# A change to a kernel

A Trainium2 kernel in raw Bass. Each change is traced through the code before it is run; then its result is given, and at the end why.

## The inputs

From the reference program:

~~~python
kernel_name = 'mk_gnn_ffn_d2_gnn_r8_d0b781'
~~~

The reference program's inputs, by name, type and shape:

~~~text
x: float32 [2500, 256]
src: int32 [80000]
dst: int32 [80000]
edge_type_8: int32 [80000]
L0_gnn_basis: float32 [4, 256, 256]
L0_gnn_comp: float32 [8, 4]
L0_gnn_loop_weight: float32 [256, 256]
L0_gnn_bias_param: float32 [256]
L0_ffn_attention_mask: float32 [8, 1, 1, 512]
L0_ffn_wr: float32 [256, 1]
L0_ffn_br: float32 [1]
L0_ffn_w1: float32 [256, 1024]
L0_ffn_b1: float32 [1024]
L0_ffn_w2: float32 [1024, 256]
L0_ffn_b2: float32 [256]
L1_gnn_g0: float32 [256]
L1_gnn_b0: float32 [256]
L1_gnn_W1a: float32 [256, 256]
L1_gnn_b1a: float32 [256]
L1_gnn_g1: float32 [256]
L1_gnn_bt1: float32 [256]
L1_gnn_W1b: float32 [256, 256]
L1_gnn_b1b: float32 [256]
L1_gnn_W2a: float32 [256, 256]
L1_gnn_b2a: float32 [256]
L1_gnn_g2: float32 [256]
L1_gnn_bt2: float32 [256]
L1_gnn_W2b: float32 [256, 256]
L1_gnn_b2b: float32 [256]
L1_ffn_sW1: float32 [256, 256]
L1_ffn_sb1: float32 [256]
L1_ffn_sW2: float32 [256, 128]
L1_ffn_sb2: float32 [128]
L1_ffn_sW3: float32 [128, 256]
L1_ffn_sb3: float32 [256]
L1_ffn_eW1: float32 [4, 256, 128]
L1_ffn_eb1: float32 [4, 128]
L1_ffn_eW2: float32 [4, 128, 64]
L1_ffn_eb2: float32 [4, 64]
L1_ffn_eW3: float32 [4, 64, 256]
L1_ffn_eb3: float32 [4, 256]
L1_ffn_gW: float32 [256, 4]
L1_ffn_gb: float32 [4]
~~~

## The kernel

This version passes the check below. Parts that the changes do not touch are left out, as marked.

~~~python
from contextlib import ExitStack
import concourse.bass as bass
from concourse import mybir
F32 = mybir.dt.float32
BF16 = mybir.dt.bfloat16
I32 = mybir.dt.int32
U16 = mybir.dt.uint16
ALU = mybir.AluOpType
ACT = mybir.ActivationFunctionType
AX = mybir.AxisListType.X
P = 128
N = 2500
D = 256
KD = D // P
E = 80000
TP = 125
NT = N // TP
TG = 4
G = NT // TG
GN = TP * TG
CH = E // P
CJ = CH // TP
U = 4
PRE = U
PAD = PRE + CH + 3 * U
R = 8
NB = 4
H = 1024
HM = H // P
KEEP = 1249
EPS = 1e-5
NE = 4
EH1, EH2 = 128, 64
FAR = 4096.0
PARTS = 3
EXACT = 254.0
AB_ACT, AB_DVE = (0, 2, 4), (1, 3)
AB = 5
TB = 8
M3 = ((7, 5, 6), (2, 3, 4))
BLOCKS = [(0, 8), (8, 16), (16, 20)]
class Count:
    def __init__(self, sem):
        self.sem, self.base, self.k, self.reg, self.per = sem, 0, 0, None, 0
    def step(self, ins):
        ins.then_inc(self.sem, 1)
        self.k += 1
        return self.at(self.k)
    def at(self, k):
        return self.base + k if self.reg is None else self.reg * self.per + (self.base + k)
    def enter(self, reg, per):
        self.base, self.k, self.reg, self.per = self.base + self.k, 0, reg, per
    def leave(self, trips):
        assert self.k == self.per, (self.k, self.per)
        self.base, self.k, self.reg = self.base + trips * self.per, 0, None
def gnn_ffn_kernel(nc, a, out, h_table, x_table):
    with ExitStack() as ctx:
        def sb(name, shape, dt=F32):
            return ctx.enter_context(nc.sbuf_tensor(name, shape, dt))
        def sem(name):
            return ctx.enter_context(nc.semaphore(name))
        bank = [ctx.enter_context(nc.psum_tensor(f"bank{i}", [P, 512], F32)) for i in range(8)]
        bank16 = [b[:, :].bitcast(BF16) for b in bank]
        class Area:
            def __init__(self, name, words):
                self.t, self.words, self.n = sb(name, [P, words]), words, 0
            def take(self, words, parts=P, dt=None):
                v = self.t[0:parts, self.n:self.n + words]
                self.n += words
                assert self.n <= self.words, (self.n, self.words)
                return v if dt is None else v.bitcast(dt)
            def anew(self, at=0):
                self.n = at
                return self
        NH = N // 2
        X = sb("X", [TP, NT, D])
# ... lines 77 to 80 left out
        ident = sb("ident", [P, P])
        ident16 = sb("ident16", [P, P], BF16)
        ones = sb("ones", [P, P])
# ... lines 84 to 88 left out
        tile_lo = sb("tile_lo", [NT, 1])
        tile_hi = sb("tile_hi", [NT, 1])
        earlier = sb("earlier", [TP, TG * NE * NE])
        src_of = sb("src_of", [P, PAD], I32)
        dst_of = sb("dst_of", [P, PAD])
        rng = sb("rng", [1, 3 * NT], I32)
# ... lines 95 to 108 left out
        comp_bc = sb("comp_bc", [P, R * NB])
# ... lines 110 to 112 left out
        cmax = sb("cmax", [TP, 2, CJ])
        lohi = sb("lohi", [NT, 2])
# ... lines 115 to 123 left out
        W0 = adj.take(KD * (R + 1) * D).rearrange("p (k n) -> p k n", k=KD)
        basis = adj.take(NB * KD * D).rearrange("p (b k o) -> p b k o", b=NB, k=KD)
        hst = adj.take(2 * R * D, TP).rearrange("p (u n) -> p u n", u=2)
        pT0 = adj.take(KD * GN).rearrange("p (k n) -> p k n", k=KD)
        edge_i = adj.take(3 * CJ * P, TP, I32).rearrange("p (a n) -> p a n", a=3)
        edge_f = adj.take(3 * CJ * P, TP).rearrange("p (a n) -> p a n", a=3)
        spread = adj.take(2 * CH, TP).rearrange("p (a n) -> p a n", a=2)
        near = adj.take(CH, NT)
        chunk_no = adj.take(CH, NT)
        bias_row = adj.take(D, 1)
        lo_row = adj.take(2 * NT, 1)
# ... lines 135 to 142 left out
        hrow_of = mid.take(PAD, P, I32)
        agg = low.anew().take(NT * D, TP).rearrange("p (t d) -> p t d", t=NT)
        AT = adj.anew().take(NT * NH, TP, BF16).rearrange("p (t n) -> p t n", t=NT)
        at_flat = adj.anew().take(NT * NH, TP, BF16)
        XT = rows.anew().take(KD * N).rearrange("p (k n) -> p k n", k=KD)
        mid.anew()
        WB = mid.take(N)
# ... lines 150 to 158 left out
        Y = rows.anew().take(NT * D, TP).rearrange("p (t d) -> p t d", t=NT)
        Ys = mid.anew().take(PARTS * NT * D // 2, TP, BF16).rearrange("p (t s d) -> p t s d", s=PARTS, t=NT)
        ZT = mid.anew(mid.words - KD * N).take(KD * N).rearrange("p (g k n) -> p g k n", g=G, k=KD)
# ... lines 162 to 186 left out
        sb3_row, gb_row = adj.take(D, 1), adj.take(NE, 1)
        small = adj.take(8 * TG * NE, TP).rearrange("p (i n) -> p i n", i=8)
        pair = adj.take(2 * TG * NE * NE, TP).rearrange("p (i n) -> p i n", i=2)
        ld_edges, ld_x, ld_w0 = sem("ld_edges"), sem("ld_x"), sem("ld_w0")
        ld_small, ld_ffn, ld_gin, ld_moe = sem("ld_small"), sem("ld_ffn"), sem("ld_gin"), sem("ld_moe")
        consts = sem("consts")
        dve_order = sem("dve_order")
        dve_passed, sp_passed, pool_passed = sem("dve_passed"), sem("sp_passed"), sem("pool_passed")
        edges_f, edges_t, edges_ev = sem("edges_f"), sem("edges_t"), sem("edges_ev")
        spread_ok, spread_bc, lohi_ok, lohi_t, rng_ok = (sem(n) for n in (
            "spread_ok", "spread_bc", "lohi_ok", "lohi_t", "rng_ok"))
        ln_var, ln_rstd, ln_nrm, ln_t, ln_ev, ln_kept = (sem(n) for n in (
            "ln_var", "ln_rstd", "ln_nrm", "ln_t", "ln_ev", "ln_kept"))
        w0_ok, h_mm, h_act, h_dve, hst_free, h_stored, table_ok = (sem(n) for n in (
            "w0_ok", "h_mm", "h_act", "h_dve", "hst_free", "h_stored", "table_ok"))
        hst_dma = [sem(f"hst_dma{i}") for i in range(2)]
        used, hot, slot_ok = sem("used"), sem("hot"), sem("slot_ok")
# ... lines 204 to 220 left out
        LN = {"stage0": 0, "stage1": 1, "stage2": 2, "stage3": 3}
        @block.sync
        def _(sp):
            def node_dma(dst, src, lo, hi, s):
                sp.dma_start(dst(0, lo), src(0, lo)).then_inc(s, 16)
                sp.dma_start(dst(lo, hi), src(lo, hi)).then_inc(s, 16)
            for i, name in enumerate(("src", "edge_type_8", "dst")):
                v = a[name].rearrange("(p n) -> p n", p=TP)
                node_dma(lambda l, h: edge_i[l:h, i, :], lambda l, h: v[l:h, :], 112, TP, ld_edges)
            xv = a["x"].rearrange("(t p) d -> p t d", p=TP)
            node_dma(lambda l, h: X[l:h, :, :], lambda l, h: xv[l:h, :, :], 112, TP, ld_x)
            sp.dma_start(basis, a["L0_gnn_basis"].rearrange("b (k p) o -> p b k o", p=P)).then_inc(ld_w0, 16)
            sp.dma_start(W0[:, :, R * D:(R + 1) * D],
                         a["L0_gnn_loop_weight"].rearrange("(k p) o -> p k o", p=P)).then_inc(ld_w0, 16)
            sp.dma_start(comp_bc[:, :], a["L0_gnn_comp"].rearrange("r b -> (r b)").partition_broadcast(P)).then_inc(ld_w0, 16)
            sp.dma_start(bias_row, a["L0_gnn_bias_param"].unsqueeze(0)).then_inc(ld_w0, 16)
            hv = h_table.rearrange("(t p r) o -> t p (r o)", p=TP, r=R)
            with sp.Fori(0, NT // 2) as g:
                for u in range(2):
# ... lines 240 to 243 left out
                    for lo, hi in ((0, 112), (112, TP)):
                        sp.dma_start(hv[bass.ds(g * 2 + u, 1), lo:hi, :].rearrange("a p n -> (a p) n"),
                                     hst[lo:hi, u, :]).then_inc(hst_dma[u], 16)
                    sp.wait_ge(hst_dma[u], g * 32 + 32)
                    sp.sem_inc(hst_free, 1)
# ... lines 249 to 251 left out
            sp.dma_start(w2, a["L0_ffn_w2"].rearrange("(k p) n -> p k n", p=P)).then_inc(ld_ffn, 16)
            sp.dma_start(b2_row, a["L0_ffn_b2"].unsqueeze(0)).then_inc(ld_ffn, 16)
            sp.wait_ge(f2e, 4 + NT)
            for i, name in enumerate(("L1_gnn_W1a", "L1_gnn_W1b", "L1_gnn_W2a", "L1_gnn_W2b")):
# ... lines 256 to 318 left out
            def col(dst, name, **kw):
                pool.dma_start(dst, a[name].rearrange("(m p) -> p m", **kw)).then_inc(ld_small, 16)
# ... lines 321 to 330 left out
            def ln_root(g, ln):
                pool.wait_ge(ln_var, g + (ln * G + 1))
                pool.tensor_tensor(rstd[:, bass.ds(g * TG, TG)], veps[:, :], half[0:TP, 0:TG], ALU.pow).then_inc(ln_rstd, 1)
# ... lines 334 to 385 left out
        def _(dve):
            order = Count(dve_order)
            def link(ins):
                dve.wait_ge(dve_order, order.step(ins))
            dve.wait_ge(ld_edges, 96)
            order.step(nc.vector.tensor_copy(edge_f[:, 0, :], edge_i[:, 0, :]))
            order.step(nc.vector.tensor_copy(edge_f[:, 1, :], edge_i[:, 1, :]))
            link(nc.vector.tensor_copy(edge_f[:, 2, :], edge_i[:, 2, :]))
            nc.vector.scalar_tensor_tensor(out=edge_f[:, 1, :], in0=edge_f[:, 0, :], scalar=float(R),
                                           in1=edge_f[:, 1, :], op0=ALU.mult, op1=ALU.add).then_inc(edges_f, 1)
            targets = edge_f[:, 2, :].rearrange("p (j e) -> p j e", j=CJ)
            order.step(nc.vector.tensor_reduce(cmax[:, 0, :], targets, AX, ALU.max))
            link(nc.vector.tensor_reduce(cmax[:, 1, :], targets, AX, ALU.min))
            dve.wait_ge(consts, 17)
            order.step(nc.vector.tensor_copy(ident16[:, :], ident[:, :]))
            for i in range(2):
                nc.vector.tensor_tensor(
                    spread[:, i, :].rearrange("p (q j) -> p q j", j=CJ),
                    ident[0:TP, 0:TP].unsqueeze(2).to_broadcast([TP, TP, CJ]),
                    cmax[:, i, :].unsqueeze(1).to_broadcast([TP, TP, CJ]), ALU.mult).then_inc(spread_ok, 1)
            for i, dst in enumerate((src_of, hrow_of, dst_of)):
                dve.wait_ge(edges_t, i + 1)
                v = dst[:, PRE:PRE + CH].rearrange("p (q j) -> p j q", j=CJ)
                nc.vector.tensor_copy(v[:, 0:4, :], bank[2 * i][:, 0:4 * TP].rearrange("p (j q) -> p j q", j=4)).then_inc(edges_ev, 1)
                nc.vector.tensor_copy(v[:, 4, :], bank[2 * i + 1][:, 0:TP]).then_inc(edges_ev, 1)
            for i, (limit, op, far, red) in enumerate(((tile_lo, ALU.is_lt, FAR, ALU.min), (tile_hi, ALU.is_ge, -FAR, ALU.max))):
                dve.wait_ge(spread_bc, i + 1)
                for b, lo, hi in ((0, 0, 512), (1, 512, CH)):
                    src = bank[(6, 0)[i] + b][0:NT, 0:hi - lo]
                    link(nc.vector.tensor_scalar(near[:, lo:hi], src, limit[:, :], far, op, ALU.mult))
                link(nc.vector.tensor_tensor(near[:, 0:CH], near[:, 0:CH], chunk_no, ALU.add))
                link(nc.vector.tensor_reduce(lohi[:, i:i + 1], near[:, 0:CH], AX, red))
            link(nc.vector.tensor_scalar(lohi[:, 0:1], lohi[:, 0:1], float(CH - 1), None, ALU.min))
            link(nc.vector.tensor_tensor(lohi[:, 1:2], lohi[:, 1:2], lohi[:, 0:1], ALU.max))
            link(nc.vector.tensor_scalar(lohi[:, 1:2], lohi[:, 1:2], 1.0, None, ALU.add))
            nc.vector.scalar_tensor_tensor(out=lohi[:, 1:2], in0=lohi[:, 0:1], scalar=float(2 * U + 1), in1=lohi[:, 1:2],
                                           op0=ALU.add, op1=ALU.max).then_inc(lohi_ok, 1)
            dve.wait_ge(lohi_t, 1)
            dve.wait_ge(edges_ev, 6)
            link(nc.vector.tensor_copy(lo_row, bank[2][0:1, 0:2 * NT]))
            firsts, ends, skips = (rng[:, i * NT:(i + 1) * NT] for i in range(3))
            link(nc.vector.tensor_tensor(skips, lo_row[:, 0:NT], lo_row[:, NT:2 * NT], ALU.subtract))
            link(nc.vector.tensor_scalar(skips, skips, U - 1, None, ALU.bitwise_and))
            order.step(nc.vector.tensor_scalar(ends, lo_row[:, NT:2 * NT], float(PRE), None, ALU.add))
            link(nc.vector.tensor_scalar(firsts, lo_row[:, 0:NT], float(PRE), None, ALU.add))
            nc.vector.tensor_tensor(firsts, firsts, skips, ALU.subtract).then_inc(rng_ok, 1)
            dve.wait_ge(ld_w0, 64)
            for b in range(NB):
                for r in range(R):
                    w = W0[:, :, r * D:(r + 1) * D]
                    c = comp_bc[:, r * NB + b:r * NB + b + 1]
                    if b == 0:
                        order.step(nc.vector.tensor_scalar(w, basis[:, b, :, :], c, None, ALU.mult))
                    else:
                        dve.wait_ge(dve_order, order.at(order.k - R + 1))
                        order.step(nc.vector.scalar_tensor_tensor(out=w, in0=basis[:, b, :, :], scalar=c, in1=w,
                                                                  op0=ALU.mult, op1=ALU.add))
            dve.wait_ge(dve_order, order.at(order.k))
            dve.sem_inc(w0_ok, 1)
            def mean_of(g, j):
                return means[:, bass.ds(g * TG + j, 1)]
            def layernorm(g, ln):
                for j in range(TG):
                    s = order.step(nc.vector.bn_stats(stats[:, j, :], X[:, bass.ds(g * TG + j, 1), :].rearrange("p a d -> p (a d)")))
                dve.wait_ge(dve_order, s)
                dve.sem_inc(dve_passed, 1)
                for j in range(TG):
                    s = order.step(nc.vector.bn_aggr(mv[:, j, :], stats[:, j, :]))
                dve.wait_ge(dve_order, s)
                nc.vector.tensor_scalar(veps[:, :], mv[:, :, 1], EPS, None, ALU.add).then_inc(ln_var, 1)
                link(nc.vector.tensor_copy(means[:, bass.ds(g * TG, TG)], mv[:, :, 0]))
                dve.wait_ge(ln_rstd, g + (ln * G + 1))
                dve.wait_ge(ln_t, g + (ln * G + 1))
                if ln == 1:
                    dve.wait_ge(ln_kept, g + 1)
                for j in range(TG):
                    nc.vector.tensor_scalar(nrm[:, j, :], X[:, bass.ds(g * TG + j, 1), :].rearrange("p a d -> p (a d)"),
                                            mean_of(g, j), rstd[:, bass.ds(g * TG + j, 1)], ALU.subtract, ALU.mult).then_inc(ln_nrm, 1)
            dve.wait_ge(ld_x, 32)
            LN_STEPS = 2 * TG + 1
            with dve.Fori(0, G) as g:
                order.enter(g, LN_STEPS)
                layernorm(g, 0)
                for j in range(TG):
                    dve.wait_ge(hst_free, g * TG + (j + 1))
                    for b in (2, 3):
                        dve.wait_ge(h_mm, g * (5 * TG) + (5 * j + b + 1))
                        nc.vector.tensor_copy(hst[:, j % 2, b * 512:(b + 1) * 512], bank[2 + b][0:TP, :]).then_inc(h_dve, 1)
                    dve.wait_ge(h_mm, g * (5 * TG) + (5 * j + 5))
                    xt = X[:, bass.ds(g * TG + j, 1), :].rearrange("p a d -> p (a d)")
                    nc.vector.tensor_tensor(xt, xt, bank[6][0:TP, 0:D], ALU.add).then_inc(h_dve, 1)
            order.leave(G)
            made = dve.alloc_register("made")
            dve.reg_mov(made, 0)
            dve.wait_ge(rng_ok, 1)
            def hots(t, col, offset, rows_of=None):
                n = dve.snap(made, min_val=0, max_val=NT * PAD)
                for u in range(U):
# ... lines 484 to 486 left out
                    dve.wait_ge(used, n + (u + 1))
                    nc.vector.tensor_copy(slot[:, u:u + 1], hrow_of[:, bass.ds(c, 1)]).then_inc(slot_ok, 1)
                    targets = node_no[:, bass.ds(t * TP, P)]
                    nc.vector.tensor_scalar(hot16[:, u, :], targets, dst_of[:, bass.ds(c, 1)], None, ALU.is_equal).then_inc(hot, 1)
                    nc.vector.tensor_scalar(hot_src[:, u, :], node_no[:, 0:N], src_of[:, bass.ds(c, 1)], None, ALU.is_equal).then_inc(hot, 1)
                    nc.vector.tensor_scalar(onehot[:, u, :], targets, dst_of[:, bass.ds(c, 1)], None, ALU.is_equal).then_inc(hot, 1)
                dve.reg_add(made, made, U)
            def read_rows(t):
                dve.wait_ge(tile_sum, t + 1)
                dve.wait_ge(at_t, t * len(BLOCKS) + 1)
                dve.wait_ge(over_ok, t + 1)
                for i in AB_DVE:
                    nc.vector.tensor_copy(abf[:, i * GN:(i + 1) * GN], bank[1 + i][0:TP, 0:GN]).then_inc(a_dve, 1)
            def hot_tile(t, before):
                first = dve.value_load(rng[0:1, bass.ds(t, 1)], min_val=1, max_val=PRE + CH - 1)
                end = dve.value_load(rng[0:1, bass.ds(t + NT, 1)], min_val=PRE + 1, max_val=PRE + CH + 2 * U)
                hots(t, first, U - 1, t - 1 if before else None)
                with dve.Fori(first + U, end, U) as c:
                    hots(t, c, 0)
# ... lines 506 to 559 left out
            def first_ffn(g):
                for j in range(TG):
                    dve.wait_ge(f2, g * TG + (2 * (j // 2) + 2))
                    xt = X[:, bass.ds(g * TG + j, 1), :].rearrange("p a d -> p (a d)")
                    s = order.step(nc.vector.scalar_tensor_tensor(
                        out=xt, in0=bank[4 + j // 2][0:TP, j % 2 * D:(j % 2 + 1) * D],
                        scalar=gate_w[:, bass.ds(g * TG + j, 1)], in1=xt, op0=ALU.mult, op1=ALU.add))
                dve.wait_ge(dve_order, s)
                dve.sem_inc(f2e, TG)
                layernorm(g, 2)
            def bn_group(g):
                dve.wait_ge(ln_t, g + (2 * G + 2))
                for k in range(KD):
                    nc.vector.bn_stats(bn_st[:, k, bass.ds(g, 1), :].rearrange("p a s -> p (a s)"),
                                       bank[k][:, 0:GN]).then_inc(ln_ev, 1)
# ... lines 575 to 581 left out
            def bn_affine(i_gamma, i_beta, times):
                for k in range(KD):
                    s = order.step(nc.vector.bn_aggr(bn_mv[:, k, :], bn_st[:, k, :, :].rearrange("p g s -> p (g s)")))
                dve.wait_ge(dve_order, s)
                nc.vector.tensor_scalar(bn_ve[:, :], bn_mv[:, :, 1], EPS, None, ALU.add).then_inc(bn_ve_ok, 1)
                dve.wait_ge(bn_rs_ok, times)
                link(nc.vector.tensor_tensor(bn_sc[:, :], bn_rs[:, :], gin_col[:, i_gamma, :], ALU.mult))
                link(nc.vector.tensor_tensor(bn_ms[:, :], bn_mv[:, :, 0], bn_sc[:, :], ALU.mult))
                link(nc.vector.tensor_tensor(bn_bi[:, :], gin_col[:, i_beta, :], bn_ms[:, :], ALU.subtract))
# ... lines 591 to 598 left out
            def split(g, layer):
                n = 2 * G * layer
                ts = bass.ds(g * TG, TG)
                dve.wait_ge(split_a, g * 2 + (n + 1))
                nc.vector.tensor_tensor(res, Y[:, ts, :], Ys[:, ts, 0, :], ALU.subtract).then_inc(split_d, 1)
                dve.wait_ge(split_d, g * 2 + (n + 1))
                dve.wait_ge(split_a, g * 2 + (n + 2))
                nc.vector.tensor_tensor(Ys[:, ts, 2, :], res, Ys[:, ts, 1, :], ALU.subtract).then_inc(split_d, 1)
# ... lines 607 to 667 left out
            def v3(i):
                return small[:, i, :].rearrange("p (t e) -> p t e", t=TG)
            def over_e(col):
                return col.unsqueeze(2).to_broadcast([TP, TG, NE])
# ... lines 672 to 718 left out
        def _(act):
            def ln_copy(g, ln, dst):
                act.wait_ge(ln_t, g + (ln * G + 2))
                for k in range(KD):
                    nc.scalar.activation(dst(k), bank[k][:, 0:GN], ACT.Copy).then_inc(ln_ev, 1)
            with act.Fori(0, G) as g:
                ln_copy(g, 0, lambda k: pT0[:, k, :])
                for j in range(TG):
                    act.wait_ge(hst_free, g * TG + (j + 1))
                    for b in (0, 1):
                        act.wait_ge(h_mm, g * (5 * TG) + (5 * j + b + 1))
                        nc.scalar.activation(hst[:, j % 2, b * 512:(b + 1) * 512], bank[2 + b][0:TP, :], ACT.Copy).then_inc(h_act, 1)
            act.wait_ge(consts, 17)
            with act.Fori(0, NT) as t:
                act.wait_ge(tile_sum, t + 1)
                act.wait_ge(at_t, t * len(BLOCKS) + 1)
                act.wait_ge(over_ok, t + 1)
                for i in AB_ACT:
                    nc.scalar.activation(abf[:, i * GN:(i + 1) * GN], bank[1 + i][0:TP, 0:GN], ACT.Copy).then_inc(a_act, 1)
                    if i == 0:
                        nc.scalar.activation(agg[:, bass.ds(t, 1), :].rearrange("p a d -> p (a d)"), bank[0][0:TP, 0:D], ACT.Copy).then_inc(tile_read, 1)
                for b, (lo, hi) in enumerate(BLOCKS):
                    act.wait_ge(at_t, t * len(BLOCKS) + (b + 2))
                    nc.scalar.activation(AT[:, lo:hi, bass.ds(t * TP, TP)],
                                         bank16[6 + b % 2][0:TP, :].rearrange("p (s n) -> p s n", n=P)[:, 0:hi - lo, 0:TP],
                                         ACT.Copy).then_inc(at_ev, 1)
                act.wait_ge(a_act, t * 3 + 6)
                act.wait_ge(a_dve, t * 2 + 4)
# ... lines 747 to 761 left out
            def round_rows(g, layer):
                n = 2 * G * layer
                ts = bass.ds(g * TG, TG)
                if layer == 0:
                    act.wait_ge(y_ok, g * TG + TG)
                else:
                    act.wait_ge(c2e, g * TG + (TG + 2))
                nc.scalar.activation(Ys[:, ts, 0, :], Y[:, ts, :], ACT.Copy).then_inc(split_a, 1)
                act.wait_ge(split_d, g * 2 + (n + 1))
                nc.scalar.activation(Ys[:, ts, 1, :], res, ACT.Copy).then_inc(split_a, 1)
# ... lines 772 to 795 left out
                def activate(g):
                    for h in range(2):
                        act.wait_ge(c2, g * TG + (layer * NT + 2 * h + 2))
                        for k in range(KD):
                            half_z = ZT[:, bass.ds(g, 1), k, h * GN // 2:(h + 1) * GN // 2].rearrange("p a n -> p (a n)")
                            nc.scalar.activation(zs[:, h, k, :], half_z, ACT.Relu,
                                                 bias=bn_bi[:, k:k + 1], scale=bn_sc[:, k:k + 1]).then_inc(zs_ok, 1)
# ... lines 803 to 835 left out
        def _(pe):
# ... lines 837 to 858 left out
            pe.sem_inc(ln_t, 1)
            pe.sem_inc(ln_kept, 1)
            pe.sem_inc(wb_ok, 1)
            pe.wait_ge(consts, 17)
            pe.wait_ge(edges_f, 1)
            for i in range(3):
                for j in range(CJ):
                    dst = bank[2 * i + j // 4][:, (j % 4) * TP:(j % 4 + 1) * TP]
                    last = nc.tensor.transpose(dst, edge_f[:, i, j * P:(j + 1) * P], ident[0:TP, 0:TP])
                last.then_inc(edges_t, 1)
            for i in range(2):
                if i:
                    pe.wait_ge(edges_ev, 2)
                pe.wait_ge(spread_ok, i + 1)
                for b, lo, hi in ((0, 0, 512), (1, 512, CH)):
                    last = mm(bank[(6, 0)[i] + b][0:NT, 0:hi - lo], ones[0:TP, 0:NT], spread[:, i, lo:hi], start=True, stop=True)
                last.then_inc(spread_bc, 1)
            pe.wait_ge(lohi_ok, 1)
            pe.wait_ge(edges_ev, 3)
            for i in range(2):
                last = mm(bank[2][0:1, i * NT:(i + 1) * NT], lohi[:, i:i + 1], ident[0:NT, 0:NT], start=True, stop=True)
            last.then_inc(lohi_t, 1)
            pe.wait_ge(rng_ok, 1)
            def ln_transposes(g, ln, ev_before):
                pe.wait_ge(ln_nrm, g * TG + (ln * NT + TG))
                if ev_before is not None:
                    pe.wait_ge(ln_ev, ev_before)
                for k in range(KD):
                    for j in range(TG):
                        last = nc.tensor.transpose(bank[k][:, j * TP:(j + 1) * TP], nrm[:, j, k * P:(k + 1) * P], ident[0:TP, 0:TP])
                last.then_inc(ln_t, 1)
            pe.wait_ge(w0_ok, 1)
            with pe.Fori(0, G) as g:
                ln_transposes(g, 0, None)
                pe.wait_ge(ln_ev, g * KD + KD)
                for j in range(TG):
                    for b in range(5):
                        if b < 2:
                            pe.wait_ge(h_act, g * (2 * TG) + (2 * j + b + 1))
                        else:
                            pe.wait_ge(h_dve, g * (3 * TG) + (3 * j + b - 1))
                        w = 512 if b < 4 else D
                        for k in range(KD):
                            last = mm(bank[2 + b][0:TP, 0:w], pT0[:, k, j * TP:(j + 1) * TP], W0[:, k, b * 512:b * 512 + w],
                                      start=(k == 0), stop=(k == KD - 1 and b < 4))
                        if b == 4:
                            last = mm(bank[2 + b][0:TP, 0:w], ones[0:1, 0:TP], bias_row, start=False, stop=True)
                        last.then_inc(h_mm, 1)
            summed = pe.alloc_register("summed")
            pe.reg_mov(summed, 1)
            landed = pe.alloc_register("landed")
            pe.reg_mov(landed, 16)
            def chunk(t, u, n, l, new=False):
                pe.wait_ge(hot, (n - 1) * 3 + (3 * u + 2))
                for i in range(AB):
# ... lines 914 to 926 left out
            def counters():
                return (pe.snap(summed, min_val=1, max_val=4 * NT * PAD),
                        pe.snap(landed, min_val=16, max_val=4 * 16 * NT * PAD))
            def count_round():
                pe.reg_add(summed, summed, U)
                pe.reg_add(landed, landed, 16)
            def transpose_rows(t, banks):
                pe.wait_ge(a_act, t * 3 + 6)
                pe.wait_ge(a_dve, t * 2 + 4)
                for b in banks:
                    lo, hi = BLOCKS[b]
                    pe.wait_ge(at_ev, t * len(BLOCKS) + (b + 1))
                    for s in range(lo, hi):
                        last = nc.tensor.transpose(bank16[6 + b % 2][0:TP, (s - lo) * P:(s - lo) * P + TP],
                                                   abf[:, s * TP:(s + 1) * TP], ident16[0:TP, 0:TP])
                    last.then_inc(at_t, 1)
# ... lines 943 to 958 left out
                def whole_round():
                    n, l = counters()
                    for u in range(U):
                        chunk(t, u, n, l)
                    count_round()
# ... lines 964 to 1021 left out
                def few_round(new):
                    n = pe.snap(summed, min_val=1, max_val=4 * NT * PAD)
                    l = pe.snap(landed, min_val=16, max_val=4 * 16 * NT * PAD)
                    for u in range(U):
                        pe.wait_ge(few_made, n + u)
                        pe.wait_ge(few_landed[u], l)
                        mm(bank[0][:, 0:D], few_hot[:, u, :], few_msg[:, u, :], start=new and u == 0, stop=True,
                           skip_group_check=True).then_inc(few_used, 1)
                    pe.reg_add(summed, summed, U)
                    pe.reg_add(landed, landed, 16)
# ... lines 1032 to 1136 left out
GATE_STEPS = 15
_INS = ["x", "src", "dst", "edge_type_8", "L0_gnn_basis", "L0_gnn_comp", "L0_gnn_loop_weight", "L0_gnn_bias_param",
# ... lines 1139 to 1143 left out
def kernel(**inputs):
# ... lines 1145 to 1149 left out
    arrays, args = {}, {}
    for name in _INS:
        v = _np.ascontiguousarray(inputs[name])
        arrays[f"in_{name}"] = v
        args[name] = nc.dram_tensor(f"in_{name}", v.shape, _mybir.dt.from_np(v.dtype), kind="ExternalInput").ap()
    out = nc.dram_tensor("out_dram", (N, D), _mybir.dt.float32, kind="ExternalOutput").ap()
    h_table = nc.dram_tensor("h_table", (N * R, D), _mybir.dt.float32, kind="Internal").ap()
    x_table = nc.dram_tensor("x_table", (N, D), _mybir.dt.float32, kind="Internal").ap()
# ... lines 1158 to 1161 left out
~~~

## The check

Each version is built for the chip and then run in the instruction-level simulator with its race detector on. The run must end, and the outputs must be finite and agree with the reference within bounds. A version can fail by a data race, a semaphore race, a deadlock, NaN or inf, wrong values, a read of memory that it has not written, or a refusal by the build. The simulator fills memory that was never written with NaN and refuses most reads of bytes that still belong to an earlier tile.

## Change 1, to the kernel above

~~~diff
--- before.py
+++ after.py
@@ -32,6 +32,8 @@
 NE = 4
 EH1, EH2 = 128, 64
 FAR = 4096.0
+EDGE_BANKS = (7, 0, 7)
+SPREAD_BANKS = (((7, 0), (0, 0)), ((1, 0), (0, P)))
 PARTS = 3
 EXACT = 254.0
 AB_ACT, AB_DVE = (0, 2, 4), (1, 3)
@@ -187,7 +189,7 @@
         sb3_row, gb_row = adj.take(D, 1), adj.take(NE, 1)
         small = adj.take(8 * TG * NE, TP).rearrange("p (i n) -> p i n", i=8)
         pair = adj.take(2 * TG * NE * NE, TP).rearrange("p (i n) -> p i n", i=2)
-        ld_edges, ld_x, ld_w0 = sem("ld_edges"), sem("ld_x"), sem("ld_w0")
+        ld_edges, ld_x0, ld_x, ld_w0 = sem("ld_edges"), sem("ld_x0"), sem("ld_x"), sem("ld_w0")
         ld_small, ld_ffn, ld_gin, ld_moe = sem("ld_small"), sem("ld_ffn"), sem("ld_gin"), sem("ld_moe")
         consts = sem("consts")
         dve_order = sem("dve_order")
@@ -197,6 +199,7 @@
             "spread_ok", "spread_bc", "lohi_ok", "lohi_t", "rng_ok"))
         ln_var, ln_rstd, ln_nrm, ln_t, ln_ev, ln_kept = (sem(n) for n in (
             "ln_var", "ln_rstd", "ln_nrm", "ln_t", "ln_ev", "ln_kept"))
+        early_cols = sem("early_cols")
         w0_ok, h_mm, h_act, h_dve, hst_free, h_stored, table_ok = (sem(n) for n in (
             "w0_ok", "h_mm", "h_act", "h_dve", "hst_free", "h_stored", "table_ok"))
         hst_dma = [sem(f"hst_dma{i}") for i in range(2)]
@@ -224,16 +227,17 @@
             def node_dma(dst, src, lo, hi, s):
                 sp.dma_start(dst(0, lo), src(0, lo)).then_inc(s, 16)
                 sp.dma_start(dst(lo, hi), src(lo, hi)).then_inc(s, 16)
+            xv = a["x"].rearrange("(t p) d -> p t d", p=TP)
+            node_dma(lambda l, h: X[l:h, 0:TG, :], lambda l, h: xv[l:h, 0:TG, :], 112, TP, ld_x0)
+            sp.dma_start(comp_bc[:, :], a["L0_gnn_comp"].rearrange("r b -> (r b)").partition_broadcast(P)).then_inc(ld_w0, 16)
+            sp.dma_start(basis, a["L0_gnn_basis"].rearrange("b (k p) o -> p b k o", p=P)).then_inc(ld_w0, 16)
+            sp.dma_start(W0[:, :, R * D:(R + 1) * D],
+                         a["L0_gnn_loop_weight"].rearrange("(k p) o -> p k o", p=P)).then_inc(ld_w0, 16)
+            sp.dma_start(bias_row, a["L0_gnn_bias_param"].unsqueeze(0)).then_inc(ld_w0, 16)
+            node_dma(lambda l, h: X[l:h, TG:NT, :], lambda l, h: xv[l:h, TG:NT, :], 112, TP, ld_x)
             for i, name in enumerate(("src", "edge_type_8", "dst")):
                 v = a[name].rearrange("(p n) -> p n", p=TP)
                 node_dma(lambda l, h: edge_i[l:h, i, :], lambda l, h: v[l:h, :], 112, TP, ld_edges)
-            xv = a["x"].rearrange("(t p) d -> p t d", p=TP)
-            node_dma(lambda l, h: X[l:h, :, :], lambda l, h: xv[l:h, :, :], 112, TP, ld_x)
-            sp.dma_start(basis, a["L0_gnn_basis"].rearrange("b (k p) o -> p b k o", p=P)).then_inc(ld_w0, 16)
-            sp.dma_start(W0[:, :, R * D:(R + 1) * D],
-                         a["L0_gnn_loop_weight"].rearrange("(k p) o -> p k o", p=P)).then_inc(ld_w0, 16)
-            sp.dma_start(comp_bc[:, :], a["L0_gnn_comp"].rearrange("r b -> (r b)").partition_broadcast(P)).then_inc(ld_w0, 16)
-            sp.dma_start(bias_row, a["L0_gnn_bias_param"].unsqueeze(0)).then_inc(ld_w0, 16)
             hv = h_table.rearrange("(t p r) o -> t p (r o)", p=TP, r=R)
             with sp.Fori(0, NT // 2) as g:
                 for u in range(2):
@@ -387,61 +391,6 @@
             order = Count(dve_order)
             def link(ins):
                 dve.wait_ge(dve_order, order.step(ins))
-            dve.wait_ge(ld_edges, 96)
-            order.step(nc.vector.tensor_copy(edge_f[:, 0, :], edge_i[:, 0, :]))
-            order.step(nc.vector.tensor_copy(edge_f[:, 1, :], edge_i[:, 1, :]))
-            link(nc.vector.tensor_copy(edge_f[:, 2, :], edge_i[:, 2, :]))
-            nc.vector.scalar_tensor_tensor(out=edge_f[:, 1, :], in0=edge_f[:, 0, :], scalar=float(R),
-                                           in1=edge_f[:, 1, :], op0=ALU.mult, op1=ALU.add).then_inc(edges_f, 1)
-            targets = edge_f[:, 2, :].rearrange("p (j e) -> p j e", j=CJ)
-            order.step(nc.vector.tensor_reduce(cmax[:, 0, :], targets, AX, ALU.max))
-            link(nc.vector.tensor_reduce(cmax[:, 1, :], targets, AX, ALU.min))
-            dve.wait_ge(consts, 17)
-            order.step(nc.vector.tensor_copy(ident16[:, :], ident[:, :]))
-            for i in range(2):
-                nc.vector.tensor_tensor(
-                    spread[:, i, :].rearrange("p (q j) -> p q j", j=CJ),
-                    ident[0:TP, 0:TP].unsqueeze(2).to_broadcast([TP, TP, CJ]),
-                    cmax[:, i, :].unsqueeze(1).to_broadcast([TP, TP, CJ]), ALU.mult).then_inc(spread_ok, 1)
-            for i, dst in enumerate((src_of, hrow_of, dst_of)):
-                dve.wait_ge(edges_t, i + 1)
-                v = dst[:, PRE:PRE + CH].rearrange("p (q j) -> p j q", j=CJ)
-                nc.vector.tensor_copy(v[:, 0:4, :], bank[2 * i][:, 0:4 * TP].rearrange("p (j q) -> p j q", j=4)).then_inc(edges_ev, 1)
-                nc.vector.tensor_copy(v[:, 4, :], bank[2 * i + 1][:, 0:TP]).then_inc(edges_ev, 1)
-            for i, (limit, op, far, red) in enumerate(((tile_lo, ALU.is_lt, FAR, ALU.min), (tile_hi, ALU.is_ge, -FAR, ALU.max))):
-                dve.wait_ge(spread_bc, i + 1)
-                for b, lo, hi in ((0, 0, 512), (1, 512, CH)):
-                    src = bank[(6, 0)[i] + b][0:NT, 0:hi - lo]
-                    link(nc.vector.tensor_scalar(near[:, lo:hi], src, limit[:, :], far, op, ALU.mult))
-                link(nc.vector.tensor_tensor(near[:, 0:CH], near[:, 0:CH], chunk_no, ALU.add))
-                link(nc.vector.tensor_reduce(lohi[:, i:i + 1], near[:, 0:CH], AX, red))
-            link(nc.vector.tensor_scalar(lohi[:, 0:1], lohi[:, 0:1], float(CH - 1), None, ALU.min))
-            link(nc.vector.tensor_tensor(lohi[:, 1:2], lohi[:, 1:2], lohi[:, 0:1], ALU.max))
-            link(nc.vector.tensor_scalar(lohi[:, 1:2], lohi[:, 1:2], 1.0, None, ALU.add))
-            nc.vector.scalar_tensor_tensor(out=lohi[:, 1:2], in0=lohi[:, 0:1], scalar=float(2 * U + 1), in1=lohi[:, 1:2],
-                                           op0=ALU.add, op1=ALU.max).then_inc(lohi_ok, 1)
-            dve.wait_ge(lohi_t, 1)
-            dve.wait_ge(edges_ev, 6)
-            link(nc.vector.tensor_copy(lo_row, bank[2][0:1, 0:2 * NT]))
-            firsts, ends, skips = (rng[:, i * NT:(i + 1) * NT] for i in range(3))
-            link(nc.vector.tensor_tensor(skips, lo_row[:, 0:NT], lo_row[:, NT:2 * NT], ALU.subtract))
-            link(nc.vector.tensor_scalar(skips, skips, U - 1, None, ALU.bitwise_and))
-            order.step(nc.vector.tensor_scalar(ends, lo_row[:, NT:2 * NT], float(PRE), None, ALU.add))
-            link(nc.vector.tensor_scalar(firsts, lo_row[:, 0:NT], float(PRE), None, ALU.add))
-            nc.vector.tensor_tensor(firsts, firsts, skips, ALU.subtract).then_inc(rng_ok, 1)
-            dve.wait_ge(ld_w0, 64)
-            for b in range(NB):
-                for r in range(R):
-                    w = W0[:, :, r * D:(r + 1) * D]
-                    c = comp_bc[:, r * NB + b:r * NB + b + 1]
-                    if b == 0:
-                        order.step(nc.vector.tensor_scalar(w, basis[:, b, :, :], c, None, ALU.mult))
-                    else:
-                        dve.wait_ge(dve_order, order.at(order.k - R + 1))
-                        order.step(nc.vector.scalar_tensor_tensor(out=w, in0=basis[:, b, :, :], scalar=c, in1=w,
-                                                                  op0=ALU.mult, op1=ALU.add))
-            dve.wait_ge(dve_order, order.at(order.k))
-            dve.sem_inc(w0_ok, 1)
             def mean_of(g, j):
                 return means[:, bass.ds(g * TG + j, 1)]
             def layernorm(g, ln):
@@ -461,11 +410,69 @@
                 for j in range(TG):
                     nc.vector.tensor_scalar(nrm[:, j, :], X[:, bass.ds(g * TG + j, 1), :].rearrange("p a d -> p (a d)"),
                                             mean_of(g, j), rstd[:, bass.ds(g * TG + j, 1)], ALU.subtract, ALU.mult).then_inc(ln_nrm, 1)
-            dve.wait_ge(ld_x, 32)
             LN_STEPS = 2 * TG + 1
-            with dve.Fori(0, G) as g:
-                order.enter(g, LN_STEPS)
-                layernorm(g, 0)
+            dve.wait_ge(ld_x0, 32)
+            layernorm(0, 0)
+            dve.wait_ge(ld_w0, 64)
+            for r2 in range(0, R, 2):
+                for b in range(NB):
+                    for r in (r2, r2 + 1):
+                        w = W0[:, :, r * D:(r + 1) * D]
+                        c = comp_bc[:, r * NB + b:r * NB + b + 1]
+                        if b == 0:
+                            order.step(nc.vector.tensor_scalar(w, basis[:, b, :, :], c, None, ALU.mult))
+                        else:
+                            dve.wait_ge(dve_order, order.at(order.k - 1))
+                            order.step(nc.vector.scalar_tensor_tensor(out=w, in0=basis[:, b, :, :], scalar=c, in1=w,
+                                                                      op0=ALU.mult, op1=ALU.add))
+                dve.wait_ge(dve_order, order.at(order.k))
+                dve.sem_inc(w0_ok, 1)
+            def prepare_edges():
+                dve.wait_ge(ld_edges, 96)
+                order.step(nc.vector.tensor_copy(edge_f[:, 0, :], edge_i[:, 0, :]))
+                order.step(nc.vector.tensor_copy(edge_f[:, 1, :], edge_i[:, 1, :]))
+                link(nc.vector.tensor_copy(edge_f[:, 2, :], edge_i[:, 2, :]))
+                nc.vector.scalar_tensor_tensor(out=edge_f[:, 1, :], in0=edge_f[:, 0, :], scalar=float(R),
+                                               in1=edge_f[:, 1, :], op0=ALU.mult, op1=ALU.add).then_inc(edges_f, 1)
+                targets = edge_f[:, 2, :].rearrange("p (j e) -> p j e", j=CJ)
+                order.step(nc.vector.tensor_reduce(cmax[:, 0, :], targets, AX, ALU.max))
+                link(nc.vector.tensor_reduce(cmax[:, 1, :], targets, AX, ALU.min))
+                dve.wait_ge(consts, 17)
+                order.step(nc.vector.tensor_copy(ident16[:, :], ident[:, :]))
+                for i in range(2):
+                    nc.vector.tensor_tensor(
+                        spread[:, i, :].rearrange("p (q j) -> p q j", j=CJ),
+                        ident[0:TP, 0:TP].unsqueeze(2).to_broadcast([TP, TP, CJ]),
+                        cmax[:, i, :].unsqueeze(1).to_broadcast([TP, TP, CJ]), ALU.mult).then_inc(spread_ok, 1)
+            def edge_columns(i):
+                dve.wait_ge(edges_t, i + 1)
+                dst = (src_of, hrow_of, dst_of)[i]
+                v = dst[:, PRE:PRE + CH].rearrange("p (q j) -> p j q", j=CJ)
+                nc.vector.tensor_copy(v[:, 0:4, :], bank[EDGE_BANKS[i]][:, 0:4 * TP].rearrange("p (j q) -> p j q", j=4)).then_inc(edges_ev, 1)
+                nc.vector.tensor_copy(v[:, 4, :], bank[1][:, i * TP:(i + 1) * TP]).then_inc(edges_ev, 1)
+            def chunk_limits():
+                for i, (limit, op, far, red) in enumerate(((tile_lo, ALU.is_lt, FAR, ALU.min), (tile_hi, ALU.is_ge, -FAR, ALU.max))):
+                    dve.wait_ge(spread_bc, 1)
+                    for (b, at), lo, hi in zip(SPREAD_BANKS[i], (0, 512), (512, CH)):
+                        src = bank[b][0:NT, at:at + hi - lo]
+                        link(nc.vector.tensor_scalar(near[:, lo:hi], src, limit[:, :], far, op, ALU.mult))
+                    link(nc.vector.tensor_tensor(near[:, 0:CH], near[:, 0:CH], chunk_no, ALU.add))
+                    link(nc.vector.tensor_reduce(lohi[:, i:i + 1], near[:, 0:CH], AX, red))
+                link(nc.vector.tensor_scalar(lohi[:, 0:1], lohi[:, 0:1], float(CH - 1), None, ALU.min))
+                link(nc.vector.tensor_tensor(lohi[:, 1:2], lohi[:, 1:2], lohi[:, 0:1], ALU.max))
+                link(nc.vector.tensor_scalar(lohi[:, 1:2], lohi[:, 1:2], 1.0, None, ALU.add))
+                nc.vector.scalar_tensor_tensor(out=lohi[:, 1:2], in0=lohi[:, 0:1], scalar=float(2 * U + 1), in1=lohi[:, 1:2],
+                                               op0=ALU.add, op1=ALU.max).then_inc(lohi_ok, 1)
+            def ranges():
+                dve.wait_ge(lohi_t, 1)
+                link(nc.vector.tensor_copy(lo_row, bank[0][0:1, 0:2 * NT]))
+                firsts, ends, skips = (rng[:, i * NT:(i + 1) * NT] for i in range(3))
+                link(nc.vector.tensor_tensor(skips, lo_row[:, 0:NT], lo_row[:, NT:2 * NT], ALU.subtract))
+                link(nc.vector.tensor_scalar(skips, skips, U - 1, None, ALU.bitwise_and))
+                order.step(nc.vector.tensor_scalar(ends, lo_row[:, NT:2 * NT], float(PRE), None, ALU.add))
+                link(nc.vector.tensor_scalar(firsts, lo_row[:, 0:NT], float(PRE), None, ALU.add))
+                nc.vector.tensor_tensor(firsts, firsts, skips, ALU.subtract).then_inc(rng_ok, 1)
+            def stage0(g, more, after=()):
                 for j in range(TG):
                     dve.wait_ge(hst_free, g * TG + (j + 1))
                     for b in (2, 3):
@@ -474,7 +481,19 @@
                     dve.wait_ge(h_mm, g * (5 * TG) + (5 * j + 5))
                     xt = X[:, bass.ds(g * TG + j, 1), :].rearrange("p a d -> p (a d)")
                     nc.vector.tensor_tensor(xt, xt, bank[6][0:TP, 0:D], ALU.add).then_inc(h_dve, 1)
-            order.leave(G)
+                    if j == 0 and more:
+                        layernorm(g + 1, 0)
+                    for at, step, *args in after:
+                        if at == j:
+                            step(*args)
+            dve.wait_ge(ld_x, 32)
+            stage0(0, True, ((1, prepare_edges),))
+            stage0(1, True, ((0, edge_columns, 0), (0, edge_columns, 1), (1, edge_columns, 2)))
+            with dve.Fori(2, G - 1) as g:
+                order.enter(g - 2, LN_STEPS)
+                stage0(g, True)
+            order.leave(G - 3)
+            stage0(G - 1, False, ((0, chunk_limits), (2, ranges)))
             made = dve.alloc_register("made")
             dve.reg_mov(made, 0)
             dve.wait_ge(rng_ok, 1)
@@ -721,13 +740,30 @@
                 act.wait_ge(ln_t, g + (ln * G + 2))
                 for k in range(KD):
                     nc.scalar.activation(dst(k), bank[k][:, 0:GN], ACT.Copy).then_inc(ln_ev, 1)
-            with act.Fori(0, G) as g:
-                ln_copy(g, 0, lambda k: pT0[:, k, :])
+            EARLY = (TG - 1) * TP
+            def keep_early(g):
+                act.wait_ge(ln_t, g + 2)
+                for k in range(KD):
+                    nc.scalar.activation(pT0[:, k, 0:EARLY], bank[k][:, 0:EARLY], ACT.Copy).then_inc(early_cols, 1)
+            def keep_late(g):
+                for k in range(KD):
+                    nc.scalar.activation(pT0[:, k, EARLY:GN], bank[k][:, EARLY:GN], ACT.Copy).then_inc(ln_ev, 1)
+            keep_early(0)
+            keep_late(0)
+            def stage0(g, more):
                 for j in range(TG):
+                    if j == TG - 1 and more:
+                        keep_early(g + 1)
                     act.wait_ge(hst_free, g * TG + (j + 1))
                     for b in (0, 1):
                         act.wait_ge(h_mm, g * (5 * TG) + (5 * j + b + 1))
                         nc.scalar.activation(hst[:, j % 2, b * 512:(b + 1) * 512], bank[2 + b][0:TP, :], ACT.Copy).then_inc(h_act, 1)
+                if more:
+                    act.wait_ge(h_mm, g * (5 * TG) + 5 * TG)
+                    keep_late(g + 1)
+            with act.Fori(0, G - 1) as g:
+                stage0(g, True)
+            stage0(G - 1, False)
             act.wait_ge(consts, 17)
             with act.Fori(0, NT) as t:
                 act.wait_ge(tile_sum, t + 1)
@@ -859,26 +895,6 @@
             pe.sem_inc(ln_t, 1)
             pe.sem_inc(ln_kept, 1)
             pe.sem_inc(wb_ok, 1)
-            pe.wait_ge(consts, 17)
-            pe.wait_ge(edges_f, 1)
-            for i in range(3):
-                for j in range(CJ):
-                    dst = bank[2 * i + j // 4][:, (j % 4) * TP:(j % 4 + 1) * TP]
-                    last = nc.tensor.transpose(dst, edge_f[:, i, j * P:(j + 1) * P], ident[0:TP, 0:TP])
-                last.then_inc(edges_t, 1)
-            for i in range(2):
-                if i:
-                    pe.wait_ge(edges_ev, 2)
-                pe.wait_ge(spread_ok, i + 1)
-                for b, lo, hi in ((0, 0, 512), (1, 512, CH)):
-                    last = mm(bank[(6, 0)[i] + b][0:NT, 0:hi - lo], ones[0:TP, 0:NT], spread[:, i, lo:hi], start=True, stop=True)
-                last.then_inc(spread_bc, 1)
-            pe.wait_ge(lohi_ok, 1)
-            pe.wait_ge(edges_ev, 3)
-            for i in range(2):
-                last = mm(bank[2][0:1, i * NT:(i + 1) * NT], lohi[:, i:i + 1], ident[0:NT, 0:NT], start=True, stop=True)
-            last.then_inc(lohi_t, 1)
-            pe.wait_ge(rng_ok, 1)
             def ln_transposes(g, ln, ev_before):
                 pe.wait_ge(ln_nrm, g * TG + (ln * NT + TG))
                 if ev_before is not None:
@@ -887,23 +903,60 @@
                     for j in range(TG):
                         last = nc.tensor.transpose(bank[k][:, j * TP:(j + 1) * TP], nrm[:, j, k * P:(k + 1) * P], ident[0:TP, 0:TP])
                 last.then_inc(ln_t, 1)
-            pe.wait_ge(w0_ok, 1)
-            with pe.Fori(0, G) as g:
-                ln_transposes(g, 0, None)
-                pe.wait_ge(ln_ev, g * KD + KD)
+            def edge_columns(i):
+                pe.wait_ge(edges_f, 1)
+                pe.wait_ge(ln_ev, 2 * KD)
+                if i == 2:
+                    pe.wait_ge(edges_ev, 2)
+                for j in range(CJ):
+                    dst = bank[EDGE_BANKS[i]][:, j * TP:(j + 1) * TP] if j < CJ - 1 else bank[1][:, i * TP:(i + 1) * TP]
+                    last = nc.tensor.transpose(dst, edge_f[:, i, j * P:(j + 1) * P], ident[0:TP, 0:TP])
+                last.then_inc(edges_t, 1)
+            def spread_limits():
+                pe.wait_ge(edges_ev, 6)
+                pe.wait_ge(ln_ev, G * KD)
+                pe.wait_ge(spread_ok, 2)
+                for i in range(2):
+                    for (b, at), lo, hi in zip(SPREAD_BANKS[i], (0, 512), (512, CH)):
+                        last = mm(bank[b][0:NT, at:at + hi - lo], ones[0:TP, 0:NT], spread[:, i, lo:hi], start=True, stop=True)
+                last.then_inc(spread_bc, 1)
+            def limits_to_row():
+                pe.wait_ge(lohi_ok, 1)
+                for i in range(2):
+                    last = mm(bank[0][0:1, i * NT:(i + 1) * NT], lohi[:, i:i + 1], ident[0:NT, 0:NT], start=True, stop=True)
+                last.then_inc(lohi_t, 1)
+            def stage0(g, more, after=()):
+                pe.wait_ge(early_cols, g * KD + KD)
                 for j in range(TG):
+                    if j == TG - 1:
+                        pe.wait_ge(ln_ev, g * KD + KD)
+                        if more:
+                            ln_transposes(g + 1, 0, None)
                     for b in range(5):
                         if b < 2:
                             pe.wait_ge(h_act, g * (2 * TG) + (2 * j + b + 1))
                         else:
                             pe.wait_ge(h_dve, g * (3 * TG) + (3 * j + b - 1))
+                        pe.wait_ge(w0_ok, min(b + 1, 4))
                         w = 512 if b < 4 else D
                         for k in range(KD):
-                            last = mm(bank[2 + b][0:TP, 0:w], pT0[:, k, j * TP:(j + 1) * TP], W0[:, k, b * 512:b * 512 + w],
+                            rows_t = pT0[:, k, j * TP:(j + 1) * TP]
+                            last = mm(bank[2 + b][0:TP, 0:w], rows_t, W0[:, k, b * 512:b * 512 + w],
                                       start=(k == 0), stop=(k == KD - 1 and b < 4))
                         if b == 4:
                             last = mm(bank[2 + b][0:TP, 0:w], ones[0:1, 0:TP], bias_row, start=False, stop=True)
                         last.then_inc(h_mm, 1)
+                    for at, step, *args in after:
+                        if at == j:
+                            step(*args)
+            pe.wait_ge(consts, 17)
+            ln_transposes(0, 0, None)
+            stage0(0, True)
+            stage0(1, True, ((0, edge_columns, 0), (0, edge_columns, 1), (1, edge_columns, 2), (1, pe.wait_ge, edges_ev, 6)))
+            with pe.Fori(2, G - 1) as g:
+                stage0(g, True)
+            stage0(G - 1, False, ((0, spread_limits), (2, limits_to_row)))
+            pe.wait_ge(rng_ok, 1)
             summed = pe.alloc_register("summed")
             pe.reg_mov(summed, 1)
             landed = pe.alloc_register("landed")
~~~

### Trace

1. Hunks in order.
- Constants: `EDGE_BANKS = (7, 0, 7)`, `SPREAD_BANKS` ((7,0),(0,0)),((1,0),(0,128)).
- New semaphores `ld_x0`, `early_cols`.
- SP: `X[:, 0:4]` on `ld_x0`, four weight loads on `ld_w0`, `X[:, 4:20]` on `ld_x`, edges last.
- DVE: edge prologue and W0 build removed from the start.
- DVE: `layernorm(0, 0)` first, W0 in pairs with `w0_ok` raised four times, edge work turned into functions.
- DVE: `stage0` peeled for g = 0, 1, 4, with `layernorm(g + 1, 0)` after j = 0.
- ACT: `pT0` copy split into `keep_early` (columns 0:375) and `keep_late` (375:500), banks 0 and 1.
- PE: prologue removed with its waits on `consts`, `edges_f`, `edges_ev`, `spread_ok`, `lohi_ok`, `rng_ok`.
- PE: edge transposes into banks 7, 0, 1, spread matmuls, peeled `stage0`; the removed waits return here.

2. Loads. `ld_x0` reaches 32 from two DMAs, `ld_x` 32, `ld_w0` 64, `ld_edges` 96. Each wait names the full total. `layernorm(1, 0)` reads `X[:, 4:8]` after `dve.wait_ge(ld_x, 32)`. Closed.

3. W0 build. After steps k+1 and k+2 (b = 0 for r2, r2+1), the b = 1 step for r2 waits `order.at(order.k - 1)` = k+1, its own producer. The step for r2+1 then waits k+2, also its producer. Block b covers columns b·512 to (b+1)·512, which is pair b, so `min(b + 1, 4)` matches. Block 4 and `bias_row` lie behind `ld_w0` 64 through `w0_ok`. This holds.

4. `Count`. Peeled parts use plain counts. The loop `Fori(2, 4)` has 2 trips, `reg = g - 2`, 9 steps each (4 + 4 + 1), and `leave(G - 3)` = 2. Totals agree. `ln_ev` still ends at G·KD = 10: `keep_late` runs five times with two increments.

5. `nrm` reuse. `layernorm(g+1, 0)` waits `ln_t >= g + 2` before it writes `nrm`. `ln_t` starts at 1 and group g's transposes raise it to g+2, so the reader is finished. No cycle: PE needs `ln_nrm` = 4g+8 only at j = 3, and DVE produces it after j = 0.

6. `pT0` reuse. `keep_early(g + 1)` overwrites columns 0:375, which tiles j = 0..2 of group g read. It waits `ln_t >= g + 3`, raised by transposes issued after those matmuls. The Trainium skill, page "TensorE: Matmul & The Clock Gate", states that matmuls start and end in program order, so the reads are over. `keep_late` follows `h_mm >= 20g + 20`, the last matmul of j = 3. PE waits `early_cols >= 2g + 2` and, at j = 3, `ln_ev >= 2g + 2`. The same `ln_ev` wait precedes the transposes that overwrite banks 0 and 1, and the `early_cols` wait at the top covers the early reads. Closed both ways.

7. Edge columns in group 1, PE side. After j = 0 come `edge_columns(0)` and `edge_columns(1)`. `ln_ev >= 4` means `keep_late(1)` is done with banks 0 and 1; `early_cols >= 4` was met at the top.
- i = 0: four transposes into bank 7 columns 0:500, the fifth into `bank[1][:, 0:125]`, then `edges_t` = 1.
- i = 1: four into bank 0, the fifth into `bank[1][:, 125:250]`, then `edges_t` = 2. Its waits are `edges_f >= 1` and `ln_ev >= 4`, both already met. `edges_ev` is waited on only `if i == 2`.
- i = 2, after j = 1: waits `edges_ev >= 2`, writes bank 7, then `bank[1][:, 250:375]`.

8. Edge columns, DVE side. `edge_columns(0)` waits `edges_t >= 1`, reads bank 7, then reads `bank[1][:, 0:125]` on all 128 partitions. Is that bank 1 read ordered against PE's write of `bank[1][:, 125:250]`? The read is ordered after `edges_t` 1 only. The write waits for nothing that DVE raises after the read. DVE waits `edges_t >= 2` only later, in `edge_columns(1)`. No edge joins the two in either direction. The bytes are disjoint, but the bank and all four quadrants are shared. The Trainium skill, page "PSUM — Partial Sum Buffer", states that two engines on one bank and quadrant collide even at disjoint columns, and that the guard goes by bank, not by address. In the earlier version array i used banks 2i and 2i+1 alone, so this sharing is new.

9. Timing does not supply the order. DVE reaches `edge_columns(0)` after `layernorm(2, 0)`, whose waits are `ln_rstd` (Pool, following DVE's `ln_var`) and `ln_t >= 3`, raised in group 0. Neither implies that PE has passed i = 1. PE probably finishes i = 1 first in wall time, since that layernorm is long, so a physical overlap is unlikely for this pair. The pair stays unordered on every schedule.

10. The second pair. DVE's `edge_columns(1)` reads `bank[1][:, 125:250]` as its increment 4 of `edges_ev`. PE's i = 2 writes `bank[1][:, 250:375]` behind `edges_ev >= 2` only. Is there another path? PE at j = 1 waits `h_dve` up to 12 + 3 + 3 = 18 for b = 4. In the passing code DVE's j = 0 of group 1 gives increments 13 to 15, so 18 would be j = 1's own output; the wait at g = 0, j = 0, b = 4 is 3 before any DVE copy, which means `h_dve` is pre-raised by 3 in lines left out. The value 18 is then DVE's j = 0 add, which precedes `edge_columns`. No order follows. Here overlap in time is plausible: PE is released at `edges_ev` 2, while DVE goes on to read bank 0 and then bank 1, and PE's fifth transpose lands in bank 1 in the same window. Bank 7 itself is safe, as `edges_ev >= 2` covers its read.

11. After the edges. `pe.wait_ge(edges_ev, 6)` precedes group 2's transposes into banks 0 and 1. `edges_ev` is raised by DVE alone, in queue order. DVE reaches `edge_columns(2)` after j = 1, needing `edges_t` 3, which PE gives after its own j = 1. There is no cycle. `edges_f` comes from DVE group 0, j = 1, which needs nothing later from PE.

12. Spread in group 4. Writes: bank 7 0:512, bank 0 0:113, bank 1 0:512, bank 0 128:241. They follow `ln_ev >= 10`, and all four precede the single `spread_bc` increment. Two `start=True` matmuls share bank 0 without accumulation, which clears bits and keeps data. `limits_to_row` writes bank 0 after `lohi_ok`, behind the linked reads. `ranges` reads 40 columns after `lohi_t`, and `pe.wait_ge(rng_ok, 1)` guards later use. The dropped `dve.wait_ge(edges_ev, 6)` is a same-engine wait; the later readers in `hots` are partly left out, and many waited steps lie between.

13. Left out: the writers of `consts`, `tile_lo`, `chunk_no`, the `mid` layout around `hrow_of`, Pool's use of `rng`, and the presets of `h_act`, `h_dve`, `hst_free`. Operand legality: PE transposes read SBUF fp32 and write PSUM, DVE and ACT read PSUM with one PSUM input each. PSUM use stays at eight banks and SBUF does not grow.

14. Weighing. Counts, deadlock and byte-level hazards close. Two bank 1 pairs, PE write against DVE read (steps 8 and 10), have no ordering semaphore. The first met is i = 1's fifth transpose against DVE's read of `bank[1][:, 0:125]`. The check counts a PSUM bank conflict as a data race. A pass would need the detector to compare bytes only and the schedule to keep the pairs apart. The forecast is a data race on bank 1.

Verdict before the run: it fails with a data race (chance of passing: 27 in 100).

### Result

The version failed with a data race.

~~~text
PsumBankConflict: PSUM bank conflict (core 0): DVE READ(bank1) and the earlier PE WRITE(bank1) both use PSUM bank 1, partitions 0-31, and nothing orders them: the earlier instruction is PE instruction #81 and engine DVE is only synchronized with PE instructions through #76.
Prior Instruction I-3693 :  PE Matmult out=[dt.float32@bank1_set+125:[[512, 128], [1, 125]]] in=[dt.float32@ident_set:[[128, 125], [1, 125]], dt.float32@adj_set+14824:[[25000, 125], [1, 128]]] start_tensor_calc=True stop_tensor_calc=True is_transpose=True tile_size=(128, 128) tile_position=(0, 0)  update:S[edges_t]++1
Current Instruction I-765 : DVE TensorCopy out=[dt.int32@src_of_set+8:[[641, 128], [5, 125]]] in=[dt.float32@bank1_set:[[512, 128], [1, 125]]]  update:S[edges_ev]++1
~~~

## Trying a fix

Steps 8 and 10 found it. PE #81 is i = 1's fifth transpose (`bank1_set+125`, raising `edges_t`); I-765 is DVE's bank 1 read into `src_of`, synchronized through #76. Each array must wait for all earlier copies: `edges_ev` 2 for i = 1, 4 for i = 2.

~~~diff
--- before.py
+++ after.py
@@ -907,6 +907,6 @@
                 pe.wait_ge(edges_f, 1)
                 pe.wait_ge(ln_ev, 2 * KD)
-                if i == 2:
-                    pe.wait_ge(edges_ev, 2)
+                if i:
+                    pe.wait_ge(edges_ev, 2 * i)
                 for j in range(CJ):
                     dst = bank[EDGE_BANKS[i]][:, j * TP:(j + 1) * TP] if j < CJ - 1 else bank[1][:, i * TP:(i + 1) * TP]
~~~

Both bank 1 pairs close, since every later write follows the copies counted by `edges_ev`. The new risk is a deadlock: DVE raises 2 and 4 after j = 0 of group 1, needing `ln_t` 3, `edges_t` 1 and 2, which PE gives beforehand. `hots` still has its order through `edges_ev` 6 and `spread_bc`. Left-out waits and a hidden second fault remain the doubt; a pass is likely. Chance of passing: 86 in 100.

The patched version passed the check.

The run confirms that both bank 1 pairs are now ordered without a deadlock; the patched version was not run on a chip. The patch cures the fault. "Each array must wait" is too strong: DVE's first read of bank 1 could instead wait for `edges_t` 2. Only the fifth transposes need the added order, so the patch also places the four before each after DVE's copies. No other printed place needs mending.

## Why change 1 failed

The rule is in the Trainium skill, page "PSUM — Partial Sum Buffer": two engines that access one bank and quadrant at the same time collide even at disjoint columns. It decides both pairs.

In the kernel before the change array i owned banks `2 * i` and `2 * i + 1`, so `edges_t >= i + 1` was enough to order DVE's reads against the edge transposes.

On a chip an overlap raises `PSUM_COLLISION` and can return wrong reads. Whether this pair overlaps in time was not run; the long `layernorm(2, 0)` before the read makes it less likely than for array 2's write.

The trace in hindsight. Step 8 decided it, and the message names its pair.

The result settles step 14's doubt: disjoint bytes do not satisfy the detector. It also agrees with step 9, as the PE write is the earlier instruction.

The second pair, in step 10, is ordered in the patched version by `edges_ev >= 4`; no run of a version with only that fault is shown. Step 10 inferred the `h_dve` preset of 3 from a printed wait, as the lines that raise it are left out, and step 9's timing was a guess. Step 12 leaned on the partly left-out `hots`, but a printed path keeps its order: PE waits `edges_ev` 6 before it raises `spread_bc`, for which DVE waits.

To carry over. When a change packs several PE outputs into disjoint columns of one PSUM bank, list every access that PE, DVE or ACT makes to that bank and quadrant, and find a semaphore, or a chain of them, that orders each pair from two engines. A wait on the reader's own producer does not cover the next write into the same bank.
